# A change to a kernel

A Trainium2 kernel in Tile for eight cores. Each change is traced through the code before it is run; then its result is given, and at the end why.

## The inputs

From the reference program:

~~~python
kernel_name = 'mk_adaln_d2_jaxref_r8_f9ac0c'
~~~

The reference program's inputs, by name, type and shape, before any split over the cores:

~~~text
L0_attn_J: bfloat16 [4, 1024, 128]
L0_attn_W_Q: bfloat16 [128, 128]
L0_attn_W_K: bfloat16 [128, 128]
L0_attn_gamma: bfloat16 [128]
L0_attn_beta: bfloat16 [128]
L0_ffn_gate_w: bfloat16 [8, 128]
L0_ffn_gate_b: bfloat16 [8]
L0_ffn_w1: bfloat16 [8, 128, 512]
L0_ffn_b1: bfloat16 [8, 512]
L0_ffn_w2: bfloat16 [8, 512, 128]
L0_ffn_b2: bfloat16 [8, 128]
L0_c: bfloat16 [4, 128]
L0_wmod: bfloat16 [128, 768]
L1_attn_W_emb: bfloat16 [2048, 128]
L1_attn_W_anchor: bfloat16 [64, 64]
L1_attn_W_out: bfloat16 [128, 1024]
L1_attn_b_out: bfloat16 [128]
L1_ffn_w1_w: bfloat16 [512, 128]
L1_ffn_w1_s: bfloat16 [512]
L1_ffn_w2_w: bfloat16 [512, 128]
L1_ffn_w2_s: bfloat16 [512]
L1_ffn_h1_w: bfloat16 [512, 512]
L1_ffn_h1_s: bfloat16 [512]
L1_ffn_h2_w: bfloat16 [512, 512]
L1_ffn_h2_s: bfloat16 [512]
L1_ffn_w3_w: bfloat16 [128, 512]
L1_ffn_w3_s: bfloat16 [128]
L1_c: bfloat16 [4, 128]
L1_wmod: bfloat16 [128, 768]
~~~

## The kernel

This version passes the check below.

~~~python
import math
from contextlib import ExitStack
import concourse.bass as bass
import concourse.tile as tile
from concourse import mybir
from concourse.libnrt import PhysicalAddress, get_dma_mask_from_physical, logical_to_physical_core_id
from concourse.masks import make_identity
F32 = mybir.dt.float32
BF16 = mybir.dt.bfloat16
ALU = mybir.AluOpType
ACTF = mybir.ActivationFunctionType
AX = mybir.AxisListType
EPS = 1e-5
GROUP = [list(range(8))]
DEL = 0.125
CST = 1.0 / (128.0 * DEL)
def input_shard_spec():
    ab = ("core_a", "core_b")
    return {
        "L0_attn_J": (ab, "hbm", None),
        "L0_c": (ab, None),
        "L1_c": (ab, None),
    }
def kernel(tc: tile.TileContext, ins: dict, outs: list) -> None:
    nc = tc.nc
    with ExitStack() as es:
        es.enter_context(nc.allow_low_precision("bf16 activations"))
        es.enter_context(nc.allow_non_contiguous_dma("small loads"))
        cp = es.enter_context(tc.tile_pool(name="const", bufs=1))
        wp = es.enter_context(tc.tile_pool(name="work", bufs=1))
        sp = es.enter_context(tc.tile_pool(name="small", bufs=2))
        rp = es.enter_context(tc.tile_pool(name="rot", bufs=3))
        ps = es.enter_context(tc.tile_pool(name="psum", bufs=1, space=bass.MemoryType.PSUM))
        V, A, G, P = nc.vector, nc.scalar, nc.gpsimd, nc.tensor
        def py():
            return ps.tile([128, 512], F32, name="py", bufs=8)
        def pyb():
            return ps.tile([128, 1024], BF16, name="py", bufs=8)
        def sc_(a, b):
            return slice(a * b, a * b + b)
        J = ins["L0_attn_J"]
        crow = cp.tile([1, 2, 128], BF16, name="crow")
        wmod = [cp.tile([128, 768], BF16, name=f"wmod{l}") for l in range(2)]
        A.dma_start(out=crow[:, 0, :], in_=ins["L0_c"][:, :])
        A.dma_start(out=wmod[0][:], in_=ins["L0_wmod"][:, :])
        S_ = nc.sync
        x0 = wp.tile([128, 4, 128], BF16, name="x0")
        S_.dma_start(out=x0[:], in_=J[0, :, :].rearrange("(p t) d -> p t d", t=4))
        wq = cp.tile([128, 128], BF16, name="wq")
        wk = cp.tile([128, 128], BF16, name="wk")
        S_.dma_start(out=wq[:], in_=ins["L0_attn_W_Q"][:, :])
        S_.dma_start(out=wk[:], in_=ins["L0_attn_W_K"][:, :])
        stageA = cp.tile([42, 128], BF16, name="stageA")
        stageB = cp.tile([18, 128], BF16, name="stageB")
        row = lambda k: ins[k][:].rearrange("(c p) -> c p", p=128)
        S_.dma_start(out=stageA[0:1, :], in_=row("L0_attn_gamma"))
        S_.dma_start(out=stageA[1:2, :], in_=row("L0_attn_beta"))
        S_.dma_start(out=crow[:, 1, :], in_=ins["L1_c"][:, :])
        S_.dma_start(out=stageA[2:10, :], in_=ins["L0_ffn_gate_w"][:, :])
        S_.dma_start(out=stageA[10:42, :], in_=ins["L0_ffn_b1"][:, :].rearrange("e (c p) -> (e c) p", p=128))
        S_.dma_start(out=wmod[1][:], in_=ins["L1_wmod"][:, :])
        wanc = cp.tile([64, 64], BF16, name="wanc")
        S_.dma_start(out=wanc[:], in_=ins["L1_attn_W_anchor"][:, :])
        gbr = cp.tile([1, 8], BF16, name="gbr")
        S_.dma_start(out=gbr[:], in_=ins["L0_ffn_gate_b"][:].rearrange("(o d) -> o d", o=1))
        wemb = cp.tile([128, 16, 128], BF16, name="wemb")
        wembr = ins["L1_attn_W_emb"][:, :].rearrange("(k p) c -> p k c", p=128)
        wout = cp.tile([128, 1024], BF16, name="wout")
        W1 = cp.tile([128, 8, 512], BF16, name="W1")
        W2 = cp.tile([128, 8, 4, 128], BF16, name="W2")
        fw = cp.tile([128, 2, 4, 128], BF16, name="fw")
        fh = cp.tile([128, 2, 4, 512], BF16, name="fh")
        fw3 = cp.tile([128, 512], BF16, name="fw3")
        b2 = cp.tile([8, 128], BF16, name="b2")
        S_.dma_start(out=b2[:], in_=ins["L0_ffn_b2"][:, :])
        def load_bulk():
            G.memset(wemb[0:1, 0, 0:2], 0.0)
            S_.dma_start(out=wemb[:, 0:8, :], in_=wembr[:, 0:8, :])
            S_.dma_start(out=wout[:], in_=ins["L1_attn_W_out"][:, :])
            S_.dma_start(out=wemb[:, 8:16, :], in_=wembr[:, 8:16, :])
            for e in range(0, 8, 4):
                S_.dma_start(out=W1[:, e : e + 4, :], in_=ins["L0_ffn_w1"][e : e + 4, :, :].rearrange("e d h -> d e h"))
            S_.dma_start(out=stageB[0:1, :], in_=row("L1_attn_b_out"))
            S_.dma_start(out=stageB[1:2, :], in_=row("L1_ffn_w3_s"))
            for i, k in enumerate(["w1_s", "w2_s", "h1_s", "h2_s"]):
                S_.dma_start(out=stageB[2 + 4 * i : 6 + 4 * i, :], in_=row("L1_ffn_" + k))
            for e in range(0, 8, 4):
                S_.dma_start(out=W2[:, e : e + 4, :, :].rearrange("p e c d -> p (e c) d"),
                             in_=ins["L0_ffn_w2"][e : e + 4, :, :].rearrange("e (c p) d -> p (e c) d", p=128))
            for i, k in enumerate(["w1_w", "w2_w"]):
                S_.dma_start(out=fw[:, i, :, :], in_=ins["L1_ffn_" + k][:, :].rearrange("(c p) i -> p c i", p=128))
            for i, k in enumerate(["h1_w", "h2_w"]):
                S_.dma_start(out=fh[:, i, :, :], in_=ins["L1_ffn_" + k][:, :].rearrange("(c p) i -> p c i", p=128))
            S_.dma_start(out=fw3[:], in_=ins["L1_ffn_w3_w"][:, :])
        ones = cp.tile([128, 512], BF16, name="ones")
        V.memset(ones[:], 1.0)
        one11 = cp.tile([1, 1], BF16, name="one11")
        V.memset(one11[:], 1.0)
        warm = cp.tile([1, 1], F32, name="warm")
        A.activation(warm[:], one11[:], ACTF.Gelu)
        ident = cp.tile([128, 128], BF16, name="ident")
        make_identity(nc, ident[:])
        mhalf = cp.tile([128, 8], F32, name="mhalf")
        G.memset(mhalf[:], -0.5)
        ebase = cp.tile([128, 4], F32, name="ebase")
        G.memset(ebase[:], math.e)
        cst_c = cp.tile([128, 1], BF16, name="cst_c")
        V.memset(cst_c[:], CST)
        wab = cp.tile([128, 128], BF16, name="wab")
        G.memset(wab[:], 0.0)
        nms = [cp.tile([128, 128], BF16, name=f"nm{t}") for t in range(4)]
        for t in range(4):
            G.memset(nms[t][:], 0.0)
        iota8 = cp.tile([128, 8], F32, name="iota8")
        G.iota(iota8[:], pattern=[[1, 8]], base=0, channel_multiplier=0, allow_small_or_imprecise_dtypes=True)
        sel = cp.tile([128, 16, 64], BF16, name="sel")
        Cm = cp.tile([128, 128], BF16, name="Cm")
        V.tensor_scalar(Cm[:], ident[:], 1.0, -1.0 / 128.0, ALU.mult, ALU.add)
        def heat(ap, n):
            for _ in range(n):
                P.matmul(ap, lhsT=ones[:, 0:128], rhs=ones[:], start=True, stop=True)
        def bt(ap, n):
            return ap.unsqueeze(1).to_broadcast([128, n, 128])
        def run(*lists):
            lists = [list(l) for l in lists]
            while any(lists):
                for l in lists:
                    if l:
                        l.pop(0)()
        def mods_pe(l):
            cl = py()
            P.matmul(cl[:, 6:7], lhsT=crow[:, l, :], rhs=one11[:], start=True, stop=True)
            th = sp.tile([128, 1], F32, name="th")
            A.activation(th[:], cl[:, 6:7], ACTF.Tanh, scale=0.5)
            scf = sp.tile([128, 1], F32, name="scf")
            sc = sp.tile([128, 2], BF16, name="sc")
            ops = [lambda: V.scalar_tensor_tensor(scf[:], in0=th[:], scalar=1.0, in1=cl[:, 6:7], op0=ALU.add, op1=ALU.mult),
                   lambda: V.tensor_copy(sc[:, 0:1], scf[:]),
                   lambda: V.tensor_tensor(sc[:, 1:2], scf[:], sc[:, 0:1], ALU.subtract)]
            return cl, sc, ops
        def mods_mm(l, cl, sc):
            for j in range(6):
                for s_ in range(2):
                    P.matmul(cl[:, j : j + 1], lhsT=wmod[l][:, sc_(j, 128)], rhs=sc[:, s_ : s_ + 1],
                             start=(s_ == 0), stop=(s_ == 1))
        def mods_cols(l, cl):
            mc = cp.tile([128, 6], F32, name=f"mc{l}")
            D = cp.tile([128, 2], F32, name=f"D{l}")
            o = cp.tile([128, 1], F32, name=f"o{l}")
            m = cp.tile([128, 128], BF16, name=f"MTa{l}")
            ops = [lambda: V.tensor_scalar(mc[:], cl[:, 0:6], 0.5, None, ALU.mult),
                   lambda: V.tensor_scalar(D[:], mc[:, 1::3], 1.0, None, ALU.add),
                   lambda: V.scalar_tensor_tensor(o[:], in0=D[:, 0:1], scalar=-DEL, in1=mc[:, 0:1], op0=ALU.mult,
                                                  op1=ALU.add),
                   lambda: V.tensor_scalar(o[:], o[:], CST, None, ALU.mult),
                   lambda: V.tensor_scalar(m[:], ident[:], D[:, 0:1], o[:], ALU.mult, ALU.add)]
            return mc, D, m, ops
        def clampg(mc, l):
            src = mc[:, 2::3]
            sg = sp.tile([128, 2], F32, name="sg")
            g = cp.tile([128, 2], F32, name=f"g{l}")
            ops = [lambda: V.tensor_scalar(sg[:], src, 0.0, 2.0, ALU.is_ge, ALU.mult),
                   lambda: V.tensor_scalar(sg[:], sg[:], -1.0, None, ALU.add),
                   lambda: V.tensor_tensor(g[:], src, sg[:], ALU.mult),
                   lambda: V.scalar_tensor_tensor(g[:], in0=g[:], scalar=0.25, in1=sg[:], op0=ALU.max, op1=ALU.mult)]
            return g, ops
        class LN:
            def __init__(self, T, name, src):
                t_ = lambda n, w: sp.tile([128] + w, F32, name=n + name, bufs=1)
                self.st, self.mv, self.ve, self.rs, self.nb = (t_("st_", [T, 6]), t_("mv_", [T, 2]), t_("ve_", [T]),
                                                               t_("rs_", [T]), t_("nb_", [T]))
                self.src = src
            def stats(self, a, b):
                bn = lambda t: lambda: V.bn_stats(self.st[:, t, :], self.src(t))
                ag = lambda t: lambda: V.bn_aggr(self.mv[:, t, :], self.st[:, t, :])
                def fin():
                    V.tensor_scalar(self.ve[:, a:b], self.mv[:, a:b, 1], EPS, None, ALU.add)
                    G.tensor_tensor(self.rs[:, a:b], self.ve[:, a:b], mhalf[:, 0 : b - a], ALU.pow)
                return [bn(t) for t in range(a, b)] + [ag(t) for t in range(a, b)] + [fin]
            def centre(self, out, t):
                V.tensor_scalar(out, self.src(t), self.mv[:, t, 0:1], None, ALU.subtract)
            def shifted(self, out, t):
                V.tensor_scalar(out, out, self.rs[:, t : t + 1], DEL, ALU.mult, ALU.add)
            def plain(self, out, t):
                V.tensor_scalar(out, self.src(t), self.mv[:, t, 0:1], self.rs[:, t : t + 1], ALU.subtract, ALU.mult)
        ET = mybir.EngineType
        order = ExitStack()
        order.enter_context(tc.manual_schedule(engines={ET.PE, ET.Activation, ET.DVE, ET.Pool, ET.SP}))
        cl0, sc0, ops = mods_pe(0)
        L0 = LN(4, "a", lambda t: x0[:, t, :])
        h0 = wp.tile([128, 4, 128], BF16, name="h0")
        hT_p, G_p = pyb(), py()
        hs = lambda f: [lambda t=t: f(h0[:, t, :], t) for t in range(4)]
        run(L0.stats(0, 4))
        run(ops, hs(L0.centre))
        mods_mm(0, cl0, sc0)
        BT_p = py()
        P.matmul(BT_p[:, 0:128], lhsT=wk[:], rhs=wq[:], start=True, stop=True)
        BT = wp.tile([128, 128], BF16, name="BT")
        A.copy(BT[:], BT_p[:, 0:128])
        mc0, D0, MTa0, ops = mods_cols(0, cl0)
        g0, ops2 = clampg(mc0, 0)
        run(ops, hs(L0.shifted))
        for t in range(4):
            P.matmul(G_p[:, 0:128], lhsT=h0[:, t, :], rhs=h0[:, t, :], start=(t == 0), stop=(t == 3))
        Gs = [wp.tile([128, 128], BF16, name=f"Gs{i}") for i in range(2)]
        V.tensor_copy(Gs[0][:], G_p[:, 0:128])
        def pair_swap(dsts, srcs):
            with tc.collective(replica_groups=GROUP, alternate_barrier_sems=True, shared_outs=[d[:] for d in dsts],
                               sems=len(dsts)) as cc:
                for arm in tc.SwitchCoreId([ET.Pool], n=128):
                    peer = PhysicalAddress.from_phys(logical_to_physical_core_id(arm.logical ^ 1, arm.node_id_4),
                                                     node_id=arm.node_id_4)
                    for q, (d, s_) in enumerate(zip(dsts, srcs)):
                        cc.remote_dma(d[:], s_[:], remote_sem=cc.sems[q], pid=peer.pnc, routing_id=peer.rid,
                                      dma_engine_mask=0xFFFF)
                for q, d in enumerate(dsts):
                    cc.wait_inc(cc.sems[q], 16, acquire=[d[:]])
        pair_swap(Gs[1:], Gs[:1])
        load_bulk()
        G.memset(sel[:], 1.0)
        G.affine_select(out=sel[:], in_=sel[:], pattern=[[1, 16], [0, 64]], compare_op=ALU.is_equal, fill=0.0,
                        base=0, channel_multiplier=-1)
        run(ops2)
        MmB = wp.tile([128, 256], BF16, name="MmB")
        Mm = MmB[:, 0:128]
        Z_p, Mm_p, CM_p, X_p, stT_p = py(), pyb(), py(), py(), pyb()
        P.matmul(Z_p[:, 0:128], lhsT=BT[:], rhs=MTa0[:], start=True, stop=True)
        Z2 = wp.tile([128, 128], BF16, name="Z2")
        A.copy(Z2[:], Z_p[:, 0:128])
        P.transpose(Mm_p[:, 0:128], MTa0[:], ident[:])
        A.copy(Mm, Mm_p[:, 0:128])
        P.transpose(stT_p[:, 0:42], stageA[:], ident[0:42, 0:42])
        for t in range(4):
            P.transpose(hT_p[:, sc_(t, 128)], h0[:, t, :], ident[:])
        P.matmul(X_p[:, 0:128], lhsT=MTa0[:], rhs=Z2[:], start=True, stop=True)
        X = wp.tile([128, 128], BF16, name="X")
        A.mul(X[:], X_p[:, 0:128], 1.0 / math.sqrt(128.0))
        h0T = wp.tile([128, 512], BF16, name="h0T")
        A.copy(h0T[:], hT_p[:, 0:512])
        P.matmul(CM_p[:, 0:128], lhsT=Cm[:], rhs=MTa0[:], start=True, stop=True)
        cols = cp.tile([128, 42], F32, name="cols")
        A.copy(cols[:], stT_p[:, 0:42])
        HX_p = py()
        P.matmul(HX_p[:], lhsT=X[:], rhs=h0T[:], start=True, stop=True)
        HXT = wp.tile([128, 512], BF16, name="HXT")
        A.copy(HXT[:], HX_p[:])
        CMT = wp.tile([128, 128], BF16, name="CMT")
        A.copy(CMT[:], CM_p[:, 0:128])
        gwT = cp.tile([128, 8], BF16, name="gwT")
        A.copy(gwT[:], stT_p[:, 2:10])
        gc = sp.tile([128, 2], F32, name="gc")
        dg0 = cp.tile([128, 3, 128], BF16, name="dg0")
        V.tensor_scalar(gc[:], cols[:, 0:2], g0[:, 0:1], None, ALU.mult)
        for i, s_ in enumerate((gc[:, 0:1], gc[:, 1:2], g0[:, 1:2])):
            V.tensor_scalar(dg0[:, i, :], ident[:], s_, None, ALU.mult)
        Jn, Jc = py(), py()
        def jpart(dst, lhs, rhs, first):
            for t in range(4):
                P.matmul(dst[:, sc_(t, 128)], lhsT=lhs[:, sc_(t, 128)], rhs=rhs, start=(first and t == 0),
                         stop=(not first and t == 3), skip_group_check=True)
        def gm(part):
            p = py()
            for q in range(2):
                P.matmul(p[:, 0:128], lhsT=Gs[q][:], rhs=MmB[:, part * 128 : part * 128 + 128], start=(q == 0), stop=(q == 1))
            return p
        jpart(Jn, h0T, Mm, True)
        cl1, sc1, ops = mods_pe(1)
        M2_p = py()
        P.matmul(M2_p[:, 0:128], lhsT=CMT[:], rhs=dg0[:, 0, :], start=True, stop=True)
        A.copy(MmB[:, 128:256], M2_p[:, 0:128])
        run(ops)
        GM_p = gm(0)
        GM = wp.tile([128, 128], BF16, name="GM")
        V.tensor_copy(GM[:], GM_p[:, 0:128])
        jpart(Jc, h0T, MmB[:, 128:256], True)
        jpart(Jn, HXT, GM[:], False)
        GMc_p = gm(1)
        GMc = wp.tile([128, 128], BF16, name="GMc")
        A.copy(GMc[:], GMc_p[:, 0:128])
        mods_mm(1, cl1, sc1)
        jpart(Jc, HXT, GMc[:], False)
        mc1, D1, MTa1, ops = mods_cols(1, cl1)
        g1, ops2 = clampg(mc1, 1)
        xf_p = py()
        P.matmul(xf_p[:], lhsT=ident[:], rhs=x0[:].rearrange("p t d -> p (t d)"), start=True, stop=False)
        P.matmul(xf_p[:], lhsT=ones[:, 0:128], rhs=bt(dg0[:, 1, :], 4), start=False, stop=True)
        xf = wp.tile([128, 512], F32, name="xf")
        A.copy(xf[:], xf_p[:])
        rw_p = py()
        P.matmul(rw_p[:, 0:128], lhsT=ones[:, 0:128], rhs=dg0[:, 2, :], start=True, stop=True)
        gb0h = cp.tile([128, 128], BF16, name="gb0h")
        A.copy(gb0h[:], rw_p[:, 0:128])
        dga1 = cp.tile([128, 128], BF16, name="dga1")
        Wc0 = cp.tile([128, 1024], BF16, name="Wc0")
        Wc = cp.tile([128, 1024], BF16, name="Wc")
        woT = cp.tile([128, 8, 128], BF16, name="woT")
        U0 = cp.tile([128, 16, 128], BF16, name="U0")
        U = cp.tile([128, 16, 128], BF16, name="U")
        def prep_wab():
            wa_p = pyb()
            P.transpose(wa_p[0:64, 0:64], wanc[:], ident[0:64, 0:64])
            P.transpose(wa_p[64:128, 64:128], wanc[:], ident[0:64, 0:64])
            A.mul(wab[0:64, 0:64], wa_p[0:64, 0:64], 0.125)
            A.mul(wab[64:128, 64:128], wa_p[64:128, 64:128], 0.125)
        def prep_wc0(i):
            u = py()
            for k in range(4):
                P.matmul(u[:, sc_(k, 128)], lhsT=wemb[:, i * 4 + k, :], rhs=wab[:], start=True, stop=True)
            A.copy(Wc0[:, sc_(i, 512)], u[:])
        def prep_wc(i):
            u = py()
            P.matmul(u[:], lhsT=MTa1[:], rhs=Wc0[:, sc_(i, 512)], start=True, stop=True)
            A.copy(Wc[:, sc_(i, 512)], u[:])
        def prep_wo(i):
            u = py()
            for k in range(4):
                P.matmul(u[:, sc_(k, 128)], lhsT=wout[:, sc_(i * 4 + k, 128)], rhs=dga1[:], start=True, stop=True)
            A.copy(woT[:, sc_(i, 4), :].rearrange("p k o -> p (k o)"), u[:])
        def prep_u0(i, q):
            u = py()
            for k in range(4):
                h = i * 8 + k * 2 + q
                r = sc_(q, 64)
                P.matmul(u[:, sc_(k, 128)], lhsT=wemb[r, 8 + h // 2, :], rhs=woT[r, h // 2, :], start=True, stop=True)
            A.copy(U0[:, i * 8 + q : i * 8 + q + 7 : 2, :], u[:].rearrange("p (k o) -> p k o", k=4))
        def prep_u(i):
            u = py()
            P.matmul(u[:], lhsT=MTa1[:], rhs=U0[:, sc_(i, 4), :].rearrange("p k o -> p (k o)"), start=True, stop=True)
            V.tensor_copy(U[:, sc_(i, 4), :].rearrange("p k o -> p (k o)"), u[:])
        Lb = LN(4, "b", lambda t: Jn[:, sc_(t, 128)])
        x1 = wp.tile([128, 4, 128], F32, name="x1")
        Lc = LN(4, "c", lambda t: x1[:, t, :])
        xn1 = wp.tile([128, 4, 128], BF16, name="xn1")
        h1T = wp.tile([128, 512], BF16, name="h1T")
        def resid(t):
            V.scalar_tensor_tensor(x1[:, t, :], in0=Jc[:, sc_(t, 128)], scalar=Lb.rs[:, t : t + 1], in1=xf[:, sc_(t, 128)],
                                   op0=ALU.mult, op1=ALU.add)
        dgs = cp.tile([128, 17, 128], BF16, name="dgs")
        bob = cp.tile([128, 128], BF16, name="bob")
        dg = lambda a, b: [lambda i=i: V.tensor_scalar(dgs[:, i, :], ident[:], colB[:, 2 + i : 3 + i], None, ALU.mult)
                           for i in range(a, b)]
        rs_ = lambda a, b: [lambda t=t: resid(t) for t in range(a, b)]
        prep_wab()
        stB_p = pyb()
        P.transpose(stB_p[:, 0:18], stageB[:], ident[0:18, 0:18])
        colB = cp.tile([128, 19], F32, name="colB")
        A.copy(colB[:, 0:18], stB_p[:, 0:18])
        dga = lambda: V.tensor_scalar(dga1[:], ident[:], g1[:, 0:1], None, ALU.mult)
        run(Lb.stats(0, 2))
        prep_wc0(0)
        prep_wc0(1)
        run(Lb.stats(2, 4), ops, ops2)
        dga()
        prep_wo(0)
        prep_wo(1)
        run([lambda: V.tensor_tensor(colB[:, 18:19], colB[:, 1:2], g1[:, 1:2], ALU.mult)])
        run(rs_(0, 2))
        run(Lc.stats(0, 2))
        prep_u0(0, 0)
        prep_u0(0, 1)
        run(rs_(2, 4))
        run(Lc.stats(2, 4))
        prep_u0(1, 0)
        prep_u0(1, 1)
        prep_wc(0)
        prep_wc(1)
        heat(py()[:], 6)
        run(dg(0, 2))
        tp = [pyb(), pyb()]
        for i in range(2):
            for t in (2 * i, 2 * i + 1):
                Lc.plain(xn1[:, t, :], t)
                P.transpose(tp[i][:, sc_(t % 2, 128)], xn1[:, t, :], ident[:])
            if i == 0:
                run(dg(2, 4))
        for i in range(2):
            V.tensor_scalar(h1T[:, sc_(i, 256)], tp[i][:, 0:256], D0[:, 1:2], mc0[:, 3:4], ALU.mult, ALU.add)
        W2s = cp.tile([128, 32, 128], BF16, name="W2s")
        def scale_w2(e):
            G.tensor_tensor(W2s[:, sc_(e, 4), :], W2[:, e, :, :], bt(gb0h[:], 4), ALU.mult)
        gss = [None] * 8
        def up(e, c):
            if c == 0:
                gss[e] = rp.tile([128, 4, 512], BF16, name="gs", bufs=4)
            u = py()
            P.matmul(u[:], lhsT=W1[:, e, sc_(c, 128)], rhs=h1T[:], start=True, stop=True)
            A.activation(gss[e][:, c, :], u[:], ACTF.Gelu, bias=cols[:, 10 + e * 4 + c : 11 + e * 4 + c])
        for c in range(4):
            up(0, c)
        scale_w2(0)
        scale_w2(1)
        g_p = py()
        for t in range(4):
            P.matmul(g_p[:, sc_(t, 8)], lhsT=h1T[:, sc_(t, 128)], rhs=gwT[:], start=True, stop=False)
            P.matmul(g_p[:, sc_(t, 8)], lhsT=ones[0:1, 0:128], rhs=gbr[:], start=False, stop=True)
        up(1, 0)
        g = sp.tile([128, 4, 8], F32, name="g")
        V.tensor_copy(g[:], g_p[:, 0:32].rearrange("p (t e) -> p t e", t=4))
        top = sp.tile([128, 4, 8], F32, name="top")
        idx = sp.tile([128, 4, 8], mybir.dt.uint32, name="idx")
        for t in range(4):
            V.max(top[:, t, :], g[:, t, :])
        dd = sp.tile([128, 4], F32, name="dd")
        V.tensor_tensor(dd[:], top[:, :, 1], top[:, :, 0], ALU.subtract)
        ex = sp.tile([128, 4], F32, name="ex")
        G.tensor_tensor(ex[:], ebase[:], dd[:], ALU.pow)
        for e in range(2, 8):
            scale_w2(e)
        G.tensor_copy(bob[:], colB[:, 0:1].to_broadcast([128, 128]))
        b2s = cp.tile([8, 128], BF16, name="b2s")
        V.tensor_tensor(b2s[:], b2[:], gb0h[0:8, :], ALU.mult)
        for t in range(4):
            V.max_index(idx[:, t, :], top[:, t, :], g[:, t, :])
        idf = sp.tile([128, 4, 8], F32, name="idf")
        V.tensor_copy(idf[:], idx[:])
        w01 = sp.tile([128, 4, 2], F32, name="w01")
        V.tensor_scalar(w01[:, :, 0], ex[:], 1.0, None, ALU.add)
        V.reciprocal(w01[:, :, 0], w01[:, :, 0])
        V.tensor_tensor(w01[:, :, 1], ex[:], w01[:, :, 0], ALU.mult)
        wt = wp.tile([128, 4, 8], F32, name="wt")
        wt2 = wp.tile([128, 4, 8], F32, name="wt2")
        for w_, j in ((wt, 0), (wt2, 1)):
            V.tensor_tensor(w_[:], iota8[:].unsqueeze(1).to_broadcast([128, 4, 8]),
                            idf[:, :, j : j + 1].to_broadcast([128, 4, 8]), ALU.is_equal)
            V.tensor_tensor(w_[:], w_[:], w01[:, :, j : j + 1].to_broadcast([128, 4, 8]), ALU.mult)
        V.tensor_tensor(wt[:], wt[:], wt2[:], ALU.add)
        wtb = wp.tile([128, 4, 8], BF16, name="wtb")
        V.tensor_copy(wtb[:], wt[:])
        x2 = wp.tile([128, 4, 128], F32, name="x2")
        Ld = LN(4, "d", lambda t: x2[:, t, :])
        def down_mm(e, y, ts):
            for t in ts:
                for c in range(4):
                    P.matmul(y[:, sc_(t, 128)], lhsT=gss[e][:, c, sc_(t, 128)], rhs=W2s[:, e * 4 + c, :],
                             start=(c == 0), stop=(c == 3))
        def down_acc(e, y, ts):
            for t in ts:
                V.scalar_tensor_tensor(x2[:, t, :], in0=y[:, sc_(t, 128)], scalar=wt[:, t, e : e + 1],
                                       in1=(x1 if e == 0 else x2)[:, t, :], op0=ALU.mult, op1=ALU.add)
        fwT = cp.tile([128, 2, 512], BF16, name="fwT")
        fhT = cp.tile([128, 2, 4, 512], BF16, name="fhT")
        fw3T = cp.tile([128, 4, 128], BF16, name="fw3T")
        def prep_fw(i):
            u = py()
            for c in range(4):
                P.matmul(u[:, sc_(c, 128)], lhsT=fw[:, i, c, :], rhs=dgs[:, i * 4 + c, :], start=True, stop=True)
            A.copy(fwT[:, i, :], u[:])
        def prep_fh(l, i):
            u = py()
            for c in range(4):
                P.matmul(u[:, sc_(c, 128)], lhsT=fh[:, l, c, sc_(i, 128)], rhs=dgs[:, 8 + l * 4 + c, :], start=True,
                         stop=True)
            A.copy(fhT[:, l, i, :], u[:])
        def prep_fw3():
            u = py()
            for i in range(4):
                P.matmul(u[:, sc_(i, 128)], lhsT=fw3[:, sc_(i, 128)], rhs=dgs[:, 16, :], start=True, stop=True)
            A.copy(fw3T[:].rearrange("p a b -> p (a b)"), u[:])
        def extras(e):
            if e == 1:
                wT_p = pyb()
                for t in range(4):
                    P.transpose(wT_p[0:8, sc_(t, 128)], wtb[:, t, :], ident[:])
                V.tensor_copy(wT[:], wT_p[0:8, 0:512])
            if e == 2:
                bp = py()
                for t in range(4):
                    P.matmul(bp[:, sc_(t, 128)], lhsT=wT[:, sc_(t, 128)], rhs=b2s[:], start=True, stop=True)
                V.tensor_tensor(x2[:], x2[:], bp[:].rearrange("p (t d) -> p t d", t=4), ALU.add)
            if 2 <= e < 6:
                prep_u(e - 2)
            if e < 5:
                run(dg(4 + 3 * e, min(7 + 3 * e, 17)))
        wT = wp.tile([8, 512], BF16, name="wT")
        LAG = 5
        for i in range(5, 28 + LAG):
            if i < 32:
                up(i // 4, i % 4)
            if i >= LAG:
                e, t = (i - LAG) // 4, (i - LAG) % 4
                if t == 0:
                    y = py()
                down_mm(e, y, (t,))
                if t == 3:
                    down_acc(e, y, range(4))
                    extras(e)
        A.activation(warm[:], one11[:], ACTF.Exp)
        ys = [py(), py()]
        for c in range(4):
            for t in range(4):
                P.matmul(ys[t // 2][:, sc_(t, 128)], lhsT=gss[7][:, c, sc_(t, 128)], rhs=W2s[:, 28 + c, :],
                         start=(c == 0 and t % 2 == 0), stop=(c == 3 and t % 2 == 1), skip_group_check=True)
        down_acc(7, ys[0], (0, 1))
        run(Ld.stats(0, 2))
        h2 = wp.tile([128, 4, 128], BF16, name="h2")
        for t in range(2):
            Ld.centre(h2[:, t, :], t)
        down_acc(7, ys[1], (2, 3))
        for t in range(2):
            Ld.shifted(h2[:, t, :], t)
        run(Ld.stats(2, 4))
        G.tensor_tensor(Ld.nb[:, 2:4], Ld.mv[:, 2:4, 0], Ld.rs[:, 2:4], ALU.mult)
        G.tensor_scalar(Ld.nb[:, 2:4], Ld.nb[:, 2:4], -1.0, DEL, ALU.mult, ALU.add)
        x2b = wp.tile([128, 4, 128], BF16, name="x2b")
        for t in range(4):
            G.tensor_copy(x2b[:, t, :], x2[:, t, :])
        prep_fw(0)
        prep_fw(1)
        prep_fh(0, 0)
        prep_fh(0, 1)
        prep_fh(0, 2)
        heat(py()[:], 5)
        h2T = wp.tile([128, 4, 128], BF16, name="h2T")
        attn = wp.tile([128, 4, 1024], BF16, name="attn")
        aT = wp.tile([128, 4, 8, 128], BF16, name="aT")
        def shape_h2(i):
            p = pyb()
            for t in (2 * i, 2 * i + 1):
                if i:
                    A.activation(h2[:, t, :], x2[:, t, :], ACTF.Identity, scale=Ld.rs[:, t : t + 1],
                                 bias=Ld.nb[:, t : t + 1])
                P.transpose(p[:, sc_(t % 2, 128)], h2[:, t, :], ident[:])
            A.copy(h2T[:, 2 * i : 2 * i + 2, :].rearrange("p a b -> p (a b)"), p[:, 0:256])
        Ls, Es, nmTs = [None] * 4, [None] * 4, [None] * 4
        def lg_mm(t, q):
            if not q:
                Ls[t] = [None, None]
            Ls[t][q] = py()
            P.matmul(Ls[t][q][:], lhsT=h2T[:, t, :], rhs=Wc[:, sc_(q, 512)], start=True, stop=True)
        def lg_max(t, q):
            V.tensor_reduce(nms[t][:, sc_(q, 8)], Ls[t][q][:].rearrange("p (h a) -> p h a", a=64), AX.X, ALU.max,
                            negate=True)
        nm_p = pyb()
        def lg_tr(t):
            P.transpose(nm_p[:, sc_(t, 128)], nms[t][:], ident[:])
            nmTs[t] = sp.tile([128, 128], BF16, name="nmT", bufs=4)
            A.copy(nmTs[t][:], nm_p[:, sc_(t, 128)])
        def lg_exp(t):
            Es[t] = sp.tile([128, 16, 64], BF16, name="E", bufs=4)
            for q in range(2):
                P.matmul(Ls[t][q][:], lhsT=nmTs[t][:], rhs=sel[:, sc_(q, 8), :].rearrange("p h a -> p (h a)"),
                         start=False, stop=True, skip_group_check=True)
                A.activation(Es[t][:, sc_(q, 8), :].rearrange("p h a -> p (h a)"), Ls[t][q][:], ACTF.Exp)
        z1s, Zs, Rs = [None] * 4, [None] * 4, [None] * 4
        def z1(t):
            z1s[t] = sp.tile([128, 16, 32], BF16, name="z1", bufs=4)
            V.tensor_tensor(z1s[t][:], Es[t][:, :, 0:32], Es[t][:, :, 32:64], ALU.add)
        def Zr(t):
            Zs[t] = sp.tile([128, 16], F32, name="Z", bufs=4)
            V.tensor_reduce(Zs[t][:], z1s[t][:], AX.X, ALU.add)
        def Rc(t):
            Rs[t] = sp.tile([128, 16], F32, name="R", bufs=4)
            V.reciprocal(Rs[t][:], Zs[t][:])
        def scale(E_, t, a, b):
            E_.tensor_tensor(attn[:, t, a * 64 : b * 64].rearrange("p (h a) -> p h a", a=64), Es[t][:, a:b, :],
                             Rs[t][:, a:b].unsqueeze(2).to_broadcast([128, b - a, 64]), ALU.mult)
        def accum(t):
            for q in range(2):
                P.matmul(TT[q][:], lhsT=h2[:, t, :], rhs=attn[:, t, sc_(q, 512)], start=(t == 0), stop=(t == 3))
        def atrans(t):
            p = pyb()
            for k in range(8):
                P.transpose(p[:, sc_(k, 128)], attn[:, t, sc_(k, 128)], ident[:])
            A.copy(aT[:, t, :, :].rearrange("p k n -> p (k n)"), p[:])
        shape_h2(0)
        for t in range(2):
            lg_mm(t, 0)
            lg_mm(t, 1)
        lg_max(0, 0)
        lg_max(0, 1)
        shape_h2(1)
        lg_mm(2, 0)
        lg_tr(0)
        lg_max(1, 0)
        lg_max(1, 1)
        lg_exp(0)
        lg_mm(2, 1)
        lg_tr(1)
        lg_max(2, 0)
        lg_max(2, 1)
        lg_exp(1)
        lg_mm(3, 0)
        lg_mm(3, 1)
        z1(0)
        lg_max(3, 0)
        lg_tr(2)
        lg_exp(2)
        Zr(0)
        lg_max(3, 1)
        Rc(0)
        scale(G, 0, 0, 16)
        prep_fh(0, 3)
        prep_fw3()
        lg_tr(3)
        lg_exp(3)
        z1(1)
        Zr(1)
        z1(2)
        Rc(1)
        scale(G, 1, 0, 16)
        Zr(2)
        z1(3)
        Rc(2)
        scale(V, 2, 0, 8)
        Zr(3)
        scale(V, 2, 8, 16)
        Rc(3)
        scale(V, 3, 0, 8)
        scale(G, 3, 8, 16)
        prep_fh(1, 0)
        TT = [py(), py()]
        accum(0)
        atrans(0)
        prep_fh(1, 1)
        accum(1)
        atrans(1)
        accum(2)
        accum(3)
        mine = [wp.tile([128, 512], BF16, name=f"mine{q}") for q in range(2)]
        theirs = [wp.tile([128, 512], BF16, name=f"theirs{q}") for q in range(2)]
        A.copy(mine[0][:], TT[0][:])
        V.tensor_copy(mine[1][:], TT[1][:])
        pair_swap(theirs, mine)
        P_p = [py(), py()]
        S_p = [py(), py()]
        def anchors(s_, q, src):
            for k in range(4 * q, 4 * q + 4):
                P.matmul(S_p[q][:, k % 4 : k % 4 + 1], lhsT=src[:, sc_(k % 4, 128)], rhs=cst_c[:], start=(s_ == 0 and k % 4 == 0),
                         stop=(s_ == 1 and k % 4 == 3), skip_group_check=True)
            for k in range(4 * q, 4 * q + 4):
                for j in range(2):
                    P.matmul(P_p[q][64 * j : 64 * j + 64, sc_(k % 4, 128)], lhsT=src[:, sc_(2 * (k % 4) + j, 64)],
                             rhs=U[:, 2 * k + j, :], start=(s_ == 0 and k % 4 == 0), stop=(s_ == 1 and k % 4 == 3),
                             skip_group_check=True)
        anchors(0, 0, mine[0])
        anchors(0, 1, mine[1])
        atrans(2)
        atrans(3)
        anchors(1, 0, theirs[0])
        anchors(1, 1, theirs[1])
        Pm = [wp.tile([128, 4, 128], BF16, name=f"Pm{q}") for q in range(2)]
        Ri = []
        for q in range(2):
            S = wp.tile([128, 4], F32, name=f"S{q}")
            V.tensor_scalar(S[:], S_p[q][:, 0:4], 1e-30, None, ALU.max)
            Ri.append(wp.tile([128, 4], F32, name=f"Ri{q}"))
            V.reciprocal(Ri[q][:], S[:])
        for k in range(4):
            A.mul(Pm[0][:, k, :], P_p[0][:, sc_(k, 128)], Ri[0][:, k : k + 1])
        V.tensor_tensor(Pm[1][:], P_p[1][:].rearrange("p (k o) -> p k o", k=4),
                        Ri[1][:].unsqueeze(2).to_broadcast([128, 4, 128]), ALU.mult)
        x3 = wp.tile([128, 4, 128], F32, name="x3")
        xn3 = wp.tile([128, 4, 128], BF16, name="xn3")
        h3T = wp.tile([128, 512], BF16, name="h3T")
        Le = LN(4, "e", lambda t: yps[t // 2][:, sc_(t % 2, 128)])
        yps = [py(), py()]
        for i in range(2):
            for j in range(2):
                P.matmul(yps[i][:, sc_(j, 128)], lhsT=bob[:], rhs=dga1[:], start=(j == 0), stop=False, skip_group_check=True)
                P.matmul(yps[i][:, sc_(j, 128)], lhsT=ident[:], rhs=x2b[:, 2 * i + j, :], start=False, stop=False,
                         skip_group_check=True)
            for q in range(2):
                for j in range(2):
                    for k in range(4 * q, 4 * q + 4):
                        P.matmul(yps[i][:, sc_(j, 128)], lhsT=aT[:, 2 * i + j, k, :], rhs=Pm[q][:, k % 4, :], start=False,
                                 stop=(q == 1 and j == 1 and k == 7), skip_group_check=True)
        sa, sb = Le.stats(0, 2), Le.stats(2, 4)
        run(sa)
        run(sb[:2])
        for t in range(2):
            Le.plain(xn3[:, t, :], t)
        run(sb[2:])
        A.activation(warm[:], one11[:], ACTF.Silu)
        prep_fh(1, 2)
        prep_fh(1, 3)
        for i in range(2):
            A.copy(x3[:, 2 * i : 2 * i + 2, :].rearrange("p t d -> p (t d)"), yps[i][:, 0:256])
        heat(py()[:], 4)
        f1 = wp.tile([128, 2, 4, 256], BF16, name="f1")
        f2 = wp.tile([128, 2, 4, 256], BF16, name="f2")
        f3 = wp.tile([128, 2, 4, 256], BF16, name="f3")
        fl = lambda ap: ap.rearrange("p c n -> p (c n)")
        sgs = [None, None]
        tps = [None, None]
        def ffn_norm(i):
            for t in (2 * i, 2 * i + 1):
                Le.plain(xn3[:, t, :], t)
        def ffn_tr(i):
            p = pyb()
            for t in (2 * i, 2 * i + 1):
                P.transpose(p[:, sc_(t, 128)], xn3[:, t, :], ident[:])
            V.tensor_scalar(h3T[:, sc_(i, 256)], p[:, sc_(i, 256)], D1[:, 1:2], mc1[:, 3:4], ALU.mult, ALU.add)
        def ffn_a(i):
            s_ = sp.tile([128, 1024], BF16, name="s_")
            for q in range(2):
                a_p = py()
                for c in range(2):
                    P.matmul(a_p[:, sc_(c, 256)], lhsT=fwT[:, 0, sc_(2 * q + c, 128)], rhs=h3T[:, sc_(i, 256)], start=True,
                             stop=True)
                A.activation(s_[:, sc_(q, 512)], a_p[:], ACTF.Silu)
            sgs[i] = s_
        def ffn_b(i):
            b_p = [py(), py()]
            for c in range(4):
                P.matmul(b_p[c // 2][:, sc_(c % 2, 256)], lhsT=fwT[:, 1, sc_(c, 128)], rhs=h3T[:, sc_(i, 256)], start=True,
                         stop=True)
            sgs[i] = (b_p, sgs[i])
        def ffn_gate(i):
            b_p, s_ = sgs[i]
            for q in range(2):
                V.tensor_tensor(fl(f1[:, i, 2 * q : 2 * q + 2, :]), b_p[q][:], s_[:, sc_(q, 512)], ALU.mult)
        def ffn_h(i, l, src, dst, split=False, mid=None, last=False):
            us = [py(), py(), py()] if last else [py(), py()]
            reg = lambda c: us[c - 1][:, 0:256] if last and c >= 2 else us[c // 2][:, sc_(c % 2, 256)]
            opens = lambda c: c % 2 == 0 or (last and c == 3)
            shuts = lambda c: c % 2 == 1 or (last and c == 2)
            if split:
                seq = [(c, k) for kk in range(2) for c in range(4) for k in (2 * kk, 2 * kk + 1)]
            else:
                seq = [(c, k) for c in range(4) for k in range(4)]
            for n, (c, k) in enumerate(seq):
                if n == 12 and mid:
                    mid()
                P.matmul(reg(c), lhsT=fhT[:, l, k, sc_(c, 128)], rhs=src[:, i, k, :],
                         start=(k == 0 and opens(c)), stop=(k == 3 and shuts(c)), skip_group_check=True)
                if last and k == 3 and c >= 2:
                    A.activation(dst[:, i, c, :], us[c - 1][:, 0:256], ACTF.Gelu)
                elif c % 2 == 1 and k == 3:
                    A.activation(fl(dst[:, i, c - 1 : c + 1, :]), us[c // 2][:], ACTF.Gelu)
        x4 = wp.tile([128, 2, 256], BF16, name="x4")
        every = W1
        outv = outs[0].rearrange("b n d -> (b n d)").rearrange("(r p f) -> p r f", r=8, p=128)
        def ffn_out(i):
            o_p = py()
            for c in range(4):
                for t in range(2):
                    P.matmul(o_p[:, sc_(t, 128)], lhsT=f3[:, i, c, sc_(t, 128)], rhs=fw3T[:, c, :],
                             start=(c == 0 and t == 0), stop=(c == 3 and t == 1), skip_group_check=True)
            V.tensor_tensor(x4[:, i, :], x3[:, 2 * i : 2 * i + 2, :].rearrange("p t d -> p (t d)"), o_p[:, 0:256], ALU.add)
        ffn_tr(0)
        ffn_norm(1)
        ffn_a(0)
        ffn_tr(1)
        ffn_b(0)
        ffn_gate(0)
        ffn_a(1)
        ffn_b(1)
        ffn_h(0, 0, f1, f2, split=True)
        ffn_gate(1)
        ffn_h(1, 0, f1, f2)
        ffn_h(0, 1, f2, f3)
        ffn_h(1, 1, f2, f3, mid=lambda: ffn_out(0), last=True)
        ffn_out(1)
        with tc.collective(replica_groups=GROUP, alternate_barrier_sems=True, shared_outs=[every[:]], sems=2) as cc:
            for arm in tc.SwitchCoreId([ET.Pool, ET.SP], n=128):
                rank = arm.logical % 8
                root = arm.logical - rank
                phys = [logical_to_physical_core_id(root + r, arm.node_id_4) for r in range(8)]
                masks = [get_dma_mask_from_physical(phys[r], phys[0]) for r in range(8)]
                if rank == 0:
                    cc.wait_entry_barrier(synchronizes=[])
                for i in range(2):
                    if rank:
                        dst = PhysicalAddress.from_phys(phys[0], node_id=arm.node_id_4)
                        cc.remote_dma(every[:, rank, sc_(i, 256)], x4[:, i, :], remote_sem=cc.sems[i], pid=dst.pnc,
                                      routing_id=dst.rid, dma_engine_mask=masks[rank])
                    else:
                        nc.sync.dma_start(out=outv[:, 0, sc_(i, 256)], in_=x4[:, i, :])
                        cc.wait_inc(cc.sems[i], sum(bin(m).count("1") for m in masks[1:]),
                                    acquire=[every[:, :, sc_(i, 256)]])
                        nc.sync.dma_start(out=outv[:, 1:8, sc_(i, 256)], in_=every[:, 1:8, sc_(i, 256)])
        order.close()
~~~

## The check

Each version is built for the chip and then run in the instruction-level simulator with its race detector on. The run must end, and the outputs must be finite and agree with the reference within bounds. A version can fail by a data race, a semaphore race, a deadlock, NaN or inf, wrong values, a read of memory that it has not written, or a refusal by the build. The simulator fills memory that was never written with NaN and refuses most reads of bytes that still belong to an earlier tile. Tile gives a tile its slot at its first write; tiles of one tag take their slots in the order in which the code first writes them, while other ready work may be reordered; a deadlock over slots is found when the kernel is built.

## Change 1, to the kernel above

~~~diff
--- before.py
+++ after.py
@@ -265,16 +265,16 @@
                 P.matmul(p[:, 0:128], lhsT=Gs[q][:], rhs=MmB[:, part * 128 : part * 128 + 128], start=(q == 0), stop=(q == 1))
             return p
         jpart(Jn, h0T, Mm, True)
+        GM_p = gm(0)
+        GM = wp.tile([128, 128], BF16, name="GM")
+        V.tensor_copy(GM[:], GM_p[:, 0:128])
         cl1, sc1, ops = mods_pe(1)
         M2_p = py()
         P.matmul(M2_p[:, 0:128], lhsT=CMT[:], rhs=dg0[:, 0, :], start=True, stop=True)
+        jpart(Jn, HXT, GM[:], False)
         A.copy(MmB[:, 128:256], M2_p[:, 0:128])
         run(ops)
-        GM_p = gm(0)
-        GM = wp.tile([128, 128], BF16, name="GM")
-        V.tensor_copy(GM[:], GM_p[:, 0:128])
         jpart(Jc, h0T, MmB[:, 128:256], True)
-        jpart(Jn, HXT, GM[:], False)
         GMc_p = gm(1)
         GMc = wp.tile([128, 128], BF16, name="GMc")
         A.copy(GMc[:], GMc_p[:, 0:128])
@@ -342,10 +342,6 @@
                            for i in range(a, b)]
         rs_ = lambda a, b: [lambda t=t: resid(t) for t in range(a, b)]
         prep_wab()
-        stB_p = pyb()
-        P.transpose(stB_p[:, 0:18], stageB[:], ident[0:18, 0:18])
-        colB = cp.tile([128, 19], F32, name="colB")
-        A.copy(colB[:, 0:18], stB_p[:, 0:18])
         dga = lambda: V.tensor_scalar(dga1[:], ident[:], g1[:, 0:1], None, ALU.mult)
         run(Lb.stats(0, 2))
         prep_wc0(0)
@@ -354,7 +350,6 @@
         dga()
         prep_wo(0)
         prep_wo(1)
-        run([lambda: V.tensor_tensor(colB[:, 18:19], colB[:, 1:2], g1[:, 1:2], ALU.mult)])
         run(rs_(0, 2))
         run(Lc.stats(0, 2))
         prep_u0(0, 0)
@@ -365,15 +360,17 @@
         prep_u0(1, 1)
         prep_wc(0)
         prep_wc(1)
+        stB_p = pyb()
+        P.transpose(stB_p[:, 0:18], stageB[:], ident[0:18, 0:18])
+        colB = cp.tile([128, 19], F32, name="colB")
+        A.copy(colB[:, 0:18], stB_p[:, 0:18])
+        V.tensor_tensor(colB[:, 18:19], colB[:, 1:2], g1[:, 1:2], ALU.mult)
         heat(py()[:], 6)
-        run(dg(0, 2))
         tp = [pyb(), pyb()]
         for i in range(2):
             for t in (2 * i, 2 * i + 1):
                 Lc.plain(xn1[:, t, :], t)
                 P.transpose(tp[i][:, sc_(t % 2, 128)], xn1[:, t, :], ident[:])
-            if i == 0:
-                run(dg(2, 4))
         for i in range(2):
             V.tensor_scalar(h1T[:, sc_(i, 256)], tp[i][:, 0:256], D0[:, 1:2], mc0[:, 3:4], ALU.mult, ALU.add)
         W2s = cp.tile([128, 32, 128], BF16, name="W2s")
@@ -471,7 +468,7 @@
             if 2 <= e < 6:
                 prep_u(e - 2)
             if e < 5:
-                run(dg(4 + 3 * e, min(7 + 3 * e, 17)))
+                run(dg(4 * e, min(4 * e + 4, 17)))
         wT = wp.tile([8, 512], BF16, name="wT")
         LAG = 5
         for i in range(5, 28 + LAG):
@@ -500,8 +497,8 @@
         for t in range(2):
             Ld.shifted(h2[:, t, :], t)
         run(Ld.stats(2, 4))
-        G.tensor_tensor(Ld.nb[:, 2:4], Ld.mv[:, 2:4, 0], Ld.rs[:, 2:4], ALU.mult)
-        G.tensor_scalar(Ld.nb[:, 2:4], Ld.nb[:, 2:4], -1.0, DEL, ALU.mult, ALU.add)
+        for t in range(2, 4):
+            Ld.centre(h2[:, t, :], t)
         x2b = wp.tile([128, 4, 128], BF16, name="x2b")
         for t in range(4):
             G.tensor_copy(x2b[:, t, :], x2[:, t, :])
@@ -518,8 +515,7 @@
             p = pyb()
             for t in (2 * i, 2 * i + 1):
                 if i:
-                    A.activation(h2[:, t, :], x2[:, t, :], ACTF.Identity, scale=Ld.rs[:, t : t + 1],
-                                 bias=Ld.nb[:, t : t + 1])
+                    Ld.shifted(h2[:, t, :], t)
                 P.transpose(p[:, sc_(t % 2, 128)], h2[:, t, :], ident[:])
             A.copy(h2T[:, 2 * i : 2 * i + 2, :].rearrange("p a b -> p (a b)"), p[:, 0:256])
         Ls, Es, nmTs = [None] * 4, [None] * 4, [None] * 4
@@ -558,29 +554,31 @@
         def accum(t):
             for q in range(2):
                 P.matmul(TT[q][:], lhsT=h2[:, t, :], rhs=attn[:, t, sc_(q, 512)], start=(t == 0), stop=(t == 3))
-        def atrans(t):
+        def atrans(t, E_=None):
             p = pyb()
             for k in range(8):
                 P.transpose(p[:, sc_(k, 128)], attn[:, t, sc_(k, 128)], ident[:])
-            A.copy(aT[:, t, :, :].rearrange("p k n -> p (k n)"), p[:])
+            if E_ is V:
+                V.tensor_copy(aT[:, t, :, :].rearrange("p k n -> p (k n)"), p[:])
+            else:
+                A.copy(aT[:, t, :, :].rearrange("p k n -> p (k n)"), p[:])
         shape_h2(0)
         for t in range(2):
             lg_mm(t, 0)
             lg_mm(t, 1)
         lg_max(0, 0)
+        shape_h2(1)
         lg_max(0, 1)
-        shape_h2(1)
         lg_mm(2, 0)
+        lg_mm(2, 1)
+        lg_mm(3, 0)
         lg_tr(0)
-        lg_max(1, 0)
-        lg_max(1, 1)
         lg_exp(0)
-        lg_mm(2, 1)
+        for t in (1, 2):
+            lg_max(t, 0)
+            lg_max(t, 1)
         lg_tr(1)
-        lg_max(2, 0)
-        lg_max(2, 1)
         lg_exp(1)
-        lg_mm(3, 0)
         lg_mm(3, 1)
         z1(0)
         lg_max(3, 0)
@@ -590,9 +588,8 @@
         lg_max(3, 1)
         Rc(0)
         scale(G, 0, 0, 16)
+        lg_tr(3)
         prep_fh(0, 3)
-        prep_fw3()
-        lg_tr(3)
         lg_exp(3)
         z1(1)
         Zr(1)
@@ -602,12 +599,13 @@
         Zr(2)
         z1(3)
         Rc(2)
+        Zr(3)
         scale(V, 2, 0, 8)
-        Zr(3)
+        Rc(3)
         scale(V, 2, 8, 16)
-        Rc(3)
         scale(V, 3, 0, 8)
         scale(G, 3, 8, 16)
+        prep_fw3()
         prep_fh(1, 0)
         TT = [py(), py()]
         accum(0)
@@ -633,10 +631,10 @@
                     P.matmul(P_p[q][64 * j : 64 * j + 64, sc_(k % 4, 128)], lhsT=src[:, sc_(2 * (k % 4) + j, 64)],
                              rhs=U[:, 2 * k + j, :], start=(s_ == 0 and k % 4 == 0), stop=(s_ == 1 and k % 4 == 3),
                              skip_group_check=True)
+        atrans(2)
         anchors(0, 0, mine[0])
         anchors(0, 1, mine[1])
-        atrans(2)
-        atrans(3)
+        atrans(3, V)
         anchors(1, 0, theirs[0])
         anchors(1, 1, theirs[1])
         Pm = [wp.tile([128, 4, 128], BF16, name=f"Pm{q}") for q in range(2)]
@@ -676,7 +674,7 @@
         prep_fh(1, 3)
         for i in range(2):
             A.copy(x3[:, 2 * i : 2 * i + 2, :].rearrange("p t d -> p (t d)"), yps[i][:, 0:256])
-        heat(py()[:], 4)
+        heat(py()[:], 2)
         f1 = wp.tile([128, 2, 4, 256], BF16, name="f1")
         f2 = wp.tile([128, 2, 4, 256], BF16, name="f2")
         f3 = wp.tile([128, 2, 4, 256], BF16, name="f3")
~~~

### Trace

1. Hunks in order.
 - Hunk 1: `GM_p = gm(0)`, its copy to `GM` and `jpart(Jn, HXT, GM[:], False)` move ahead of `A.copy(MmB[:, 128:256], ...)`. Touches tag "py", `Jn`, `Gs`, `MmB`.
 - Hunks 2 to 4: `stB_p`, `colB` and the column 18 product move behind `prep_wc(1)`; the calls `dg(0, 2)` and `dg(2, 4)` go.
 - Hunk 5: `extras` uses `dg(4 * e, min(4 * e + 4, 17))`.
 - Hunks 6 and 7: `Ld.nb` goes; `h2` tiles 2 and 3 come from `centre` and `shifted` on VectorE.
 - Hunk 8: `atrans` gains `E_`; the logits order changes, with seven `Ls` tiles before `lg_tr(0)`.
 - Hunks 9 and 10: `lg_tr(3)`, `prep_fw3()`, `Zr(3)` and `Rc(3)` move.
 - Hunk 11: `atrans(2)` precedes the anchors; `atrans(3, V)`.
 - Hunk 12: `heat` 4 becomes 2.

2. Hunk 1, operands. `gm(0)` reads `Gs[0]`, `Gs[1]` and `MmB[:, 0:128]`. `Gs[1]` is filled by the first `pair_swap`, whose `wait_inc(..., acquire=[d[:]])` stands far above. `MmB[:, 0:128]` is `Mm`, written by `A.copy(Mm, Mm_p[:, 0:128])`. `HXT` is copied before `CMT`, also above. The later write of `MmB[:, 128:256]` covers other columns, and `gm(1)` still follows it.

3. Does the `Jn` group still accumulate correctly? The first `jpart` sets start only at t = 0. By the Trainium skill's PSUM page this clears the written bits of the whole bank, so t = 1, 2, 3 overwrite their clear columns and set the bits. The second `jpart` has no start and adds at all four. No other matmul targets that tile between them, because `GM_p`, `cl1` and `M2_p` are separate tiles, each padded to a bank. The sum is unchanged.

4. Can hunk 1 form a cycle? PE runs `gm(0)`, the `cl1` matmul, M2, `Jn` second part, `Jc`. VectorE runs the `GM` copy, then `ops` of `mods_pe(1)`. ScalarE runs Tanh, then the M2 copy. `Jn` second part waits for the `GM` copy, which waits only for `GM_p`. Tanh needs `cl1` alone. Every edge points to earlier text. Live "py" tiles are at most `Jn`, `GM_p`, `cl1`, `M2_p`, `Jc` and leftovers being drained, so a slot is always reachable.

5. Hunks 2 to 4: is `colB` read before its new place? Its readers are `dg`, `bob` and the column 18 product. `dga` reads `g1`, and `resid` reads `Jc`, `Lb.rs` and `xf`. The closures in `dg` look the name up when called, first in `extras(0)`; `bob` comes after the `V.max` calls of the top-k code. Column 18 reads `g1`, filled by `ops2` together with `Lb.stats(2, 4)`. The copy of columns 0:18 precedes the product. No reader comes early.

6. Hunk 5 by hand. e = 0 gives 0..3, e = 1 gives 4..7, e = 2 gives 8..11, e = 3 gives 12..15, and e = 4 gives `dg(16, 17)`. That is all 17 columns. The loop runs i up to 32, so (i - 5) // 4 reaches 6 and `extras(4)` is called. The first readers of `dgs` are `prep_fw(0)`, after the loop; `prep_u` inside the loop uses `MTa1` and `U0`. Column 16 reads `colB[:, 18:19]`, written. Complete coverage, and in time.

7. Hunks 6 and 7, values. Removed: `x2 * rs + nb` with nb = -mean * rs + DEL. New: (x2 - mean), then times rs plus DEL, the same algebra with one more bf16 rounding, as tiles 0 and 1 already have. `centre` follows `run(Ld.stats(2, 4))`, so `mv` is written. `Ld.rs[:, 2:4]` is written by the Pool `pow` in `fin`. `Ld.nb` now has neither writer nor reader. The scalars are `[128, 1]` fp32, which VectorE accepts.

8. Order around `shape_h2(1)`. VectorE runs `lg_max(0, 0)`, shifted 2, shifted 3, `lg_max(0, 1)`. PE has already issued `lg_mm(0, *)` and `lg_mm(1, *)`, which need only `h2T` tiles 0 and 1. PE then transposes `h2` 2 and 3, and ScalarE copies. `lg_mm(2, 0)`, `lg_mm(2, 1)` and `lg_mm(3, 0)` read `h2T` tiles 2 and 3 after that copy. No wait points backward.

9. Slots at the logits, the tightest place. `nm_p = pyb()` is called early, but its slot comes at the first write in `lg_tr(0)`. Live then: `Ls[0]` two, `Ls[1]` two, `Ls[2]` two, `Ls[3][0]` one, giving seven; `nm_p` is the eighth of `bufs=8`. Is anything else alive? The `shape_h2` tiles end with their ScalarE copies, which need nothing later. The `heat` tile has no reader; the `prep_fh` tiles end with earlier copies; `ys` ends with `down_acc`. So `nm_p` fits if any free slot may be taken.

10. Would strict rotation change that? The order is heat, p0, L00, L01, L10, L11, p1, L20, L21, L30, `nm_p`; strictly modulo 8, `nm_p` would meet L00, which `lg_exp(0)` still needs, and that would be a cycle. The described allocator takes slots from a free pool, so `nm_p` takes the slot of p1 or another released tile. The eight just fit. `lg_mm(3, 1)` comes after `lg_exp(0)` and `lg_exp(1)`, which release four.

11. Continue the logits. `lg_tr(0)` needs both halves of `nms[0]`: maxed. `lg_exp(0)` adds onto `Ls[0]` with start False, the bits set by `lg_mm`, and both maxima have read it. For t = 1 and 2 the maxima precede `lg_tr(1)` and `lg_tr(2)`; `lg_max(3, 1)` precedes `lg_tr(3)`. `z1(0)` follows `lg_exp(0)`. Tags "nmT" and "E" have four buffers for four tiles. Consistent throughout.

12. Hunks 9 and 10. `lg_tr(3)` before `prep_fh(0, 3)` waits for `lg_max(3, 1)`, which lies behind only `z1(0)`, `Zr(0)` and earlier work. `Zr(3)` follows `z1(3)`; `Rc(3)` follows `Zr(3)`; `scale(V, 2, ...)` follows `Rc(2)`, and both scales of t = 3 follow `Rc(3)`. `fw3T` is first read in `ffn_out`, much later.

13. Hunk 11. `atrans(2)` reads `attn[:, 2]`, scaled before `accum(2)`. Its ScalarE copy follows the `mine[0]` copy. Live tiles around the anchors: the two `TT`, draining, two `S_p`, two `P_p`, and the two transposes, at most eight, while the `TT` copies need nothing later. `atrans(3, V)` reads a bf16 PSUM tile and writes SBUF; the PSUM page allows VectorE reads of any dtype. That copy precedes `V.tensor_scalar(S[:], ...)`, which waits for the swap, so it does not hang behind it. `aT[:, 3]` is read by `yps`, after it.

14. Hunk 12 drops matmuls into a tile nobody reads. The three collectives keep their order and sems.

15. Weighing. No unordered access, missing writer or changed value beyond the one more bf16 rounding of step 7 was found. The riskiest new access is the first write of `nm_p` with seven `Ls` tiles alive; it is closed by `ps.tile([128, 1024], BF16, name="py", bufs=8)`, whose eighth slot is free once the copy in `shape_h2(1)` is done. A slot deadlock is the remaining doubt. The forecast is a pass.

Verdict before the run: it passes the check (chance of passing: 87 in 100).

### Result

The version passed the check.

## Why change 1 passed

A near version read memory that it had not written, or went out of bounds:

~~~text
concourse.bass_interp.WorkerFailure: Worker process crashed during simulation: 1 (exit code 1), 2 (exit code 1), 3 (exit code 1), 4 (exit code 1), 5 (exit code 1), 6 (exit code 1), 7 (exit code 1), 8 (exit code 1)
Worker 1 raised RuntimeError: Attempt to read data for sbuf tensor dgs_527 (id: 96) accessed memory that's uninitialized
(The other workers' errors are in this exception's `raised`, and on stderr.)
~~~

From that version to this one (the hunks that bear on the fault; 8 others are left out):

~~~diff
--- before.py
+++ after.py
@@ -372,6 +372,4 @@
                 Lc.plain(xn1[:, t, :], t)
                 P.transpose(tp[i][:, sc_(t % 2, 128)], xn1[:, t, :], ident[:])
-            if i == 0:
-                run(dg(2, 4))
         for i in range(2):
             V.tensor_scalar(h1T[:, sc_(i, 256)], tp[i][:, 0:256], D0[:, 1:2], mc0[:, 3:4], ALU.mult, ALU.add)
@@ -471,5 +469,5 @@
                 prep_u(e - 2)
             if e < 5:
-                run(dg(4 + 3 * e, min(7 + 3 * e, 17)))
+                run(dg(4 * e, min(4 * e + 4, 17)))
         wT = wp.tile([8, 512], BF16, name="wT")
         LAG = 5
~~~

The easiest place to break was the coverage of `dgs`. The shortened preparation drops `run(dg(0, 2))` and `run(dg(2, 4))`, so the loop in `extras` must write all 17 diagonals before `prep_fw`, `prep_fh` and `prep_fw3` read them. The line that keeps it right is `run(dg(4 * e, min(4 * e + 4, 17)))` under `if e < 5`: it gives 0..3, 4..7, 8..11, 12..15 and 16, and `extras(4)` is reached well before `prep_fw(0)`.

The near version had also lost `run(dg(0, 2))`. It kept `run(dg(2, 4))` and `run(dg(4 + 3 * e, min(7 + 3 * e, 17)))`, which write 2..3 and 4..16. Diagonals 0 and 1 had no writer. The message names `dgs_527` as uninitialized; the first reader is likely `prep_fw(0)`, through `rhs=dgs[:, i * 4 + c, :]` with i = 0, c = 0, since the message names only the tensor. In the kernel before the change, `run(dg(0, 2))` wrote those two.

The deciding rule comes from the message and the check: a plain matmul's read of SBUF memory never written, as here of `dgs`, is refused. Tile orders accesses, but it cannot supply a missing write.

On a chip. No chip run of this version is shown, and a pass in the simulator leaves that open.

The trace in hindsight. Step 6 decided it: it ran `extras` for e = 0 to 4 and found every diagonal written before `prep_fw(0)`, the point where the near version likely fails. Recounted, four calls of four plus one make 17. Step 15 named the first write of `nm_p` as the riskiest access, with seven `Ls` tiles alive in eight slots; that count holds. Step 10 rested on the described free pool rather than on printed code, and the result settles its doubt: the build found no slot deadlock.

To carry over. When a change redistributes the slices of a buffer among fewer preparation calls, list the index range of each remaining call and check that together they cover every slice before its first reader.
